# Layer-1 logit path: two of six key chunks formed directly as a maximum on the vector engine, with leaky-ReLU chunk work re-split between vector and scalar engines

A Trainium2 kernel in raw Bass, reviewed for correctness before it was run.

## The reference

~~~python
import numpy as np
import jax
import jax.numpy as jnp
def _softmax(x, axis=-1):
    return jax.nn.softmax(x, axis=axis)
def _gelu(x):
    return jax.nn.gelu(x, approximate=True)
def _silu(x):
    return jax.nn.silu(x)
def _sigmoid(x):
    return jax.nn.sigmoid(x)
def _layernorm(x, axis=-1, eps=1e-05):
    m = jnp.mean(x, axis=axis, keepdims=True)
    v = jnp.var(x, axis=axis, keepdims=True)
    return (x - m) / jnp.sqrt(v + eps)
def _scatter_add(tgt, idx, src, axis=0):
    return tgt.at[idx].add(src)
def _segment_sum(src, seg, n):
    return jax.ops.segment_sum(src, seg, n)
kernel_name = 'mk_adj_resnorm_d2_adj_r2_e3c0b6'
def setup_inputs(seed: int=0):
    np.random.seed(seed)
    _w = jnp.asarray
    def _rec_inputs():
        import jax
        import jax.numpy as jnp
        _gk = jax.random.key(seed)
        x = -0.001003 + 1 * jax.random.normal(jax.random.fold_in(_gk, 1), (6144, 128), jnp.float32)
        _w = (1.0 + jnp.arange(6144, dtype=jnp.float32)) ** (-0.5)
        _w = _w / _w.mean()
        _pij = jnp.clip(0.000325521 * _w[:, None] * _w[None, :], 0.0, 1.0)
        _a = jax.random.uniform(jax.random.fold_in(_gk, 2), (6144, 6144)) < _pij
        adj = _a.astype(jnp.int32)
        return (x, adj)
    x, adj = _rec_inputs()
    def _L0_gnn_setup():
        import jax, jax.numpy as jnp
        import numpy as np
        M = 6144
        N = 6144
        D = 128
        TEMPERATURE = 0.07
        NEG_PAD = jnp.float32(-2 ** 32 + 1)
        key = jax.random.key(seed)
        k1, k2, k3, k4 = jax.random.split(key, 4)
        xx_anchor = jax.random.normal(k1, (M, D), dtype=jnp.float32)
        inp = jax.random.normal(k2, (N, D), dtype=jnp.float32)
        adj = (jax.random.uniform(k3, (M, N)) < 0.002).astype(jnp.int32)
        limit = jnp.sqrt(6.0 / (D + D)).astype(jnp.float32)
        weight = jax.random.uniform(k4, (D, D), minval=-limit, maxval=limit, dtype=jnp.float32)
        return {'xx_anchor': xx_anchor, 'input': inp, 'adj': adj, 'weight': weight}
    _L0_gnn_all = _L0_gnn_setup()
    _L0_gnn_in = {k: v for k, v in _L0_gnn_all.items() if k in ('input', 'weight')}
    del _L0_gnn_all
    def _L1_gnn_setup():
        import jax, jax.numpy as jnp
        import numpy as np
        ALPHA = 0.2
        NEG_BIG = -9000000000000000.0
        key = jax.random.key(seed)
        k1, k2, k3, k4 = jax.random.split(key, 4)
        N, F_IN, F_OUT = (4096, 128, 128)
        h = jax.random.normal(k1, (N, F_IN), dtype=jnp.float32)
        adj = jax.random.randint(k2, (N, N), 0, 2, dtype=jnp.int32)
        W = jax.random.normal(k3, (F_IN, F_OUT), dtype=jnp.float32) * (1.0 / np.sqrt(F_IN))
        a = jax.random.normal(k4, (2 * F_OUT, 1), dtype=jnp.float32) * (1.0 / np.sqrt(2 * F_OUT))
        return {'h': h, 'adj': adj, 'W': W, 'a': a}
    _L1_gnn_all = _L1_gnn_setup()
    _L1_gnn_in = {k: v for k, v in _L1_gnn_all.items() if k in ('W', 'a')}
    del _L1_gnn_all
    return {'x': x, 'adj': adj, 'L0_gnn_input': _L0_gnn_in['input'], 'L0_gnn_weight': _L0_gnn_in['weight'], 'L1_gnn_W': _L1_gnn_in['W'], 'L1_gnn_a': _L1_gnn_in['a']}
def reference(x, adj, L0_gnn_input, L0_gnn_weight, L1_gnn_W, L1_gnn_a):
    import jax
    import jax.numpy as jnp
    def _L0_gnn_ref(xx_anchor, input, adj, weight):
        import jax, jax.numpy as jnp
        import numpy as np
        M = 6144
        N = 6144
        D = 128
        TEMPERATURE = 0.07
        NEG_PAD = jnp.float32(-2 ** 32 + 1)
        anchor_adj = jnp.einsum('md,de,ne->mn', xx_anchor, weight, input)
        scores = jnp.where(adj > 0, anchor_adj, NEG_PAD)
        atten = jax.nn.softmax(scores / TEMPERATURE, axis=1)
        return atten @ input
    def _L1_gnn_ref(h, adj, W, a):
        import jax, jax.numpy as jnp
        import numpy as np
        ALPHA = 0.2
        NEG_BIG = -9000000000000000.0
        Wh = h @ W
        F_out = Wh.shape[1]
        a1 = a[:F_out, 0]
        a2 = a[F_out:, 0]
        e = (Wh @ a1)[:, None] + (Wh @ a2)[None, :]
        e = jnp.where(e >= 0, e, ALPHA * e)
        scores = jnp.where(adj > 0, e, NEG_BIG)
        attention = jax.nn.softmax(scores, axis=1)
        return attention @ Wh
    x = _layernorm(x + _L0_gnn_ref(x, L0_gnn_input, adj, L0_gnn_weight), axis=-1)
    x = _layernorm(x + _L1_gnn_ref(x, adj, L1_gnn_W, L1_gnn_a), axis=-1)
    return x
_drawn_inputs = setup_inputs
def setup_inputs(seed=0):
    import zlib
    import numpy as np
    out = dict(_drawn_inputs(seed))
    spreads = {}
    factors = {}
    for name, (base, spread) in spreads.items():
        noise = np.random.default_rng([zlib.crc32(name.encode()), seed]).standard_normal(out[name].shape)
        drawn = base * np.exp(spread * noise) if base else spread * noise
        out[name] = jnp.asarray(drawn.astype(out[name].dtype))
    for name, factor in factors.items():
        out[name] = (out[name] * factor).astype(out[name].dtype)
    return out
~~~

## The kernel before

This version passed the check below.

~~~python
from contextlib import ExitStack
from math import log
import concourse.bass as bass
from concourse import mybir
P = 128
W_SC = 1024
W_GR = 512
W_PC = 2048
SPLIT = 64.0
Q_SPLIT = 4.0
TEMPERATURE = 0.07
ALPHA = 0.2
EPS = 1e-5
P_SCALE = 4096.0
MASKED = -2.0 ** 100
QK_LEAD = 9
MASK_LEAD = 8
EXP_LEAD = 2
RELU_LEAD = (9, 10)
PV_LAG = 2
F32 = mybir.dt.float32
F16 = mybir.dt.float16
BF16 = mybir.dt.bfloat16
I32 = mybir.dt.int32
ALU = mybir.AluOpType
ACT = mybir.ActivationFunctionType
AX_X = mybir.AxisListType.X
def two_layer_graph_attention(nc, x, adj, inp, w0, w1, a, out):
    N, D = x.shape
    TILES = N // P
    CH = N // W_SC
    GR = N // W_GR
    PC = N // W_PC
    BLK = W_GR // P
    PAIRS = TILES // 2
    S_TOT = TILES * CH
    RING = 2 * CH
    CPP = W_PC // W_SC
    VEC_PIECE = PC - 1
    POOL_L0 = (TILES - 1) * (PC - 1)
    EARLY, EARLY_PARTS = TILES - 4, 4
    EARLY_STEP = 5
    X_PARTS = (0, 4, 24, TILES)
    CHAIN = 9
    OUT_TAKEN = 5
    assert D == P and TILES % 2 == 0
    with ExitStack() as ctx:
        def sb(name, shape, dt):
            return ctx.enter_context(nc.sbuf_tensor(name, shape, dt))
        def sem(name):
            return ctx.enter_context(nc.semaphore(name))
        adj_ring = sb("adj_ring", [P, PC, W_PC], I32)
        mask_ring = sb("mask_ring", [P, PC, W_PC], BF16)
        y = sb("y", [P, RING * W_SC], F32)
        keys = sb("keys", [P, N], F32)
        val = sb("val", [P, TILES, 2 * D], F16)
        qx = sb("qx", [P, TILES, D], F32)
        pt = sb("pt", [P, 4, 2, W_GR], F16)
        xres = sb("xres", [P, 2, D], F32)
        ident = sb("ident", [P, P], F32)
        w0_sb = sb("w0_sb", [P, D], F32)
        w1_sb = sb("w1_sb", [P, D + 1], F32)
        w1t = sb("w1t", [P, D], F32)
        a_sb = sb("a_sb", [P, 2], F32)
        wa2 = sb("wa2", [P, D], F32)
        ones = sb("ones", [P, D], F32)
        wa_sb = sb("wa_sb", [P, 2], F32)
        f1 = sb("f1", [P, TILES], F32)
        cmax = sb("cmax", [P, 2, CH], F32)
        rowmax = sb("rowmax", [P, 2], F32)
        f2_parts = sb("f2_parts", [64, N], F16)
        part_sum = sb("part_sum", [64, P], F16)
        ident_masked = sb("ident_masked", [P, P], BF16)
        ebias = sb("ebias", [P, 2], F32)
        csum = sb("csum", [P, 2, CH], F32)
        rsum = sb("rsum", [P, 2, 4], F32)
        z = sb("z", [P, 2, D], F32)
        stats = sb("stats", [P, nc.vector.BN_STATS_DIM], F32)
        moments = sb("moments", [P, nc.vector.BN_AGGR_DIM], F32)
        row_var = sb("row_var", [P, TILES], F32)
        var = sb("var", [P, TILES], F32)
        std = sb("std", [P, TILES], F32)
        rstd = sb("rstd", [P, TILES], F32)
        ps_s = ctx.enter_context(nc.psum_tensor("ps_s", [P, 2, W_SC], F32))
        ps_t = ctx.enter_context(nc.psum_tensor("ps_t", [P, 2, W_GR], F32))
        ps_o = ctx.enter_context(nc.psum_tensor("ps_o", [P, 2, W_GR], F32))
        in_landed = [sem(f"inp_landed{i}") for i in range(4)]
        x_landed = [sem(f"x_landed{i}") for i in range(3)]
        w0_landed = sem("w0_landed")
        w1_landed = sem("w1_and_a_landed")
        ident_ready = sem("ident_ready")
        vhi_ready = sem("value_high_ready")
        vlo_ready = sem("value_low_ready")
        kt_t = sem("keys_transposed")
        kt_hi = sem("keys_high_ready")
        kt_lo = sem("keys_low_ready")
        xt_t = sem("x_transposed")
        xt_sb = sem("x_transposed_copied")
        q_mm = sem("query_product_ready")
        q_hi = sem("query_high_ready")
        q_lo = sem("query_low_ready")
        adj_landed = [sem(f"adj_landed{i}") for i in range(PC)]
        mask_pool = sem("mask_ready_from_pool")
        mask_vec = sem("mask_ready_from_vector")
        pool_gate = sem("pool_gate")
        vec_gate = sem("vector_gate")
        act_gate = sem("scalar_gate")
        scores_ready = sem("scores_ready")
        masked_ready = sem("masked_ready")
        rowmax_ready = sem("rowmax_ready")
        ebias_ready = sem("exp_bias_ready")
        relu_ready = [sem("relu_ready_from_vector"), sem("relu_ready_from_scalar")]
        bit_ready = sem("no_edge_bit_ready")
        exp_ready = sem("exp_ready")
        transposed = sem("weights_transposed")
        hi_ready = sem("weight_high_ready")
        lo_ready = sem("weight_low_ready")
        pv_done = sem("value_product_done")
        xres_landed = [sem(f"residual_landed{i}") for i in range(2)]
        chain = sem("row_chain")
        var_ready = sem("variance_ready")
        std_ready = sem("std_ready")
        rstd_ready = sem("rstd_ready")
        rows_ready = sem("rows_normalised")
        x1t_t = sem("rows_transposed")
        x1t_sb = sem("rows_transposed_copied")
        w_prep = sem("weight_prep_product")
        w_copy = sem("weight_prep_copied")
        f1_ready = sem("f1_ready")
        wh_mm = sem("wh_product_ready")
        wh_hi = sem("wh_high_ready")
        wh_lo = sem("wh_low_ready")
        f2_mm = sem("f2_product_ready")
        f2_sb = sem("f2_copied")
        f2_hi = sem("f2_high_ready")
        f2_lo = sem("f2_low_ready")
        stored = sem("stored")
        kt_hl = keys[:, :].bitcast(F16).rearrange("p (h n) -> p h n", h=2)
        q_hl = qx[:, :, :].bitcast(F16).rearrange("p t (h m) -> p t h m", h=2)
        in_nat = y[:, N:2 * N].rearrange("p (b d) -> p b d", d=D)
        x1t = y[:, N:2 * N]
        xt_tmp = [pt[:, i, :, :].rearrange("p h n -> p (h n)").bitcast(F32) for i in range(2)]
        x_dram = x.rearrange("(b p) d -> p b d", p=P)
        in_dram = inp.rearrange("(b p) d -> p b d", p=P)
        out_dram = out.rearrange("(b p) d -> p b d", p=P)
        adj_dram = adj.rearrange("(t p) (q n) -> t p q n", p=P, n=W_PC)
        QB = TILES // 4
        CB = W_SC // P
        WHB = 3
        WHG = TILES // WHB
        EP = EARLY // EARLY_PARTS
        row_parts = [slice(i * EP, (i + 1) * EP) for i in range(EARLY_PARTS)] + [slice(EARLY, TILES)]
        def wait(eng, s, value):
            if not (isinstance(value, int) and value <= 0):
                eng.wait_ge(s, value)
        def y_chunk(c):
            return y[:, (c % RING) * W_SC:(c % RING + 1) * W_SC]
        block = ctx.enter_context(nc.Block())
        @block.sync
        def _(sp):
            def adjacency_piece(layer, u, j):
                done = 2 * u + j // PC
                if layer == 0 and isinstance(done, int) and done == 0:
                    pass
                elif layer == 0 and j % PC == VEC_PIECE:
                    sp.wait_ge(mask_vec, PC + done - 1)
                elif layer == 0 and isinstance(done, int) and done == 1:
                    sp.wait_ge(mask_vec, j % PC + 1)
                elif layer == 0:
                    sp.wait_ge(mask_pool, (PC - 1) * (done - 2) + j % PC + 1)
                elif isinstance(u, int) and done == 0:
                    sp.wait_ge(*((mask_vec, PC + TILES - 1) if j == VEC_PIECE else (mask_pool, POOL_L0)))
                else:
                    sp.wait_ge(mask_pool, POOL_L0 + PC * (done - 1) + j % PC + 1)
                sp.dma_start(adj_ring[:, j % PC, :], adj_dram[2 * u + j // PC, :, j % PC, :]
                             ).then_inc(adj_landed[j % PC], 16)
            def adjacency(layer, u, first=0):
                for j in range(first, 2 * PC):
                    adjacency_piece(layer, u, j)
            def quarter(i):
                r = slice(i * QB, (i + 1) * QB)
                sp.dma_start(in_nat[:, r, :], in_dram[:, r, :]).then_inc(in_landed[i], 16)
            def x_part(i):
                r = slice(X_PARTS[i], X_PARTS[i + 1])
                sp.dma_start(qx[:, r, :], x_dram[:, r, :]).then_inc(x_landed[i], 16)
            sp.dma_start(w1_sb[:, 0:D], w1).then_inc(w1_landed, 16)
            for h in range(2):
                sp.dma_start(a_sb[:, h:h + 1], a[h * D:(h + 1) * D, :]).then_inc(w1_landed, 16)
            sp.dma_start(w0_sb[:, :], w0).then_inc(w0_landed, 16)
            x_part(0)
            quarter(0)
            adjacency_piece(0, 0, 0)
            quarter(1)
            adjacency_piece(0, 0, 1)
            quarter(2)
            quarter(3)
            adjacency_piece(0, 0, 2)
            x_part(1)
            x_part(2)
            adjacency(0, 0, PC)
            with sp.Fori(1, PAIRS) as u:
                adjacency(0, u)
            adjacency(1, 0)
            with sp.Fori(1, PAIRS) as u:
                adjacency(1, u)
            for i, r in enumerate(row_parts):
                sp.wait_ge(rows_ready, len(row_parts) + i + 1)
                sp.dma_start(out_dram[:, r, :], qx[:, r, :]).then_inc(stored, 16)
            sp.wait_ge(stored, 16 * len(row_parts))
        @block.gpsimd
        def _(pool):
            nc.gpsimd.memset(ident[:, :], 0.0).then_inc(ident_ready, 1)
            nc.gpsimd.memset(ones[:, :], 1.0).then_inc(ident_ready, 1)
            pool.wait_ge(ident_ready, 2)
            nc.gpsimd.affine_select(out=ident[:, :], in_=ident[:, :], compare_op=ALU.not_equal, fill=1.0, base=0,
                                    pattern=[[-1, P]], channel_multiplier=1).then_inc(ident_ready, 1)
            pool.wait_ge(ident_ready, 3)
            nc.gpsimd.tensor_scalar(ident_masked[:, :], ident[:, :], MASKED, 0.0, ALU.mult, ALU.add).then_inc(ident_ready, 1)
            nc.gpsimd.memset(part_sum[:, :], 0.0).then_inc(ident_ready, 1)
            pool.wait_ge(ident_ready, 5)
            for part in range(2):
                nc.gpsimd.memset(part_sum[32 * part:32 * part + 1, :], 1.0).then_inc(ident_ready, 1)
                pool.wait_ge(ident_ready, 6 + part)
            def masks(u):
                for j in range(2 * PC):
                    if j % PC == VEC_PIECE or (isinstance(u, int) and j < PC):
                        continue
                    t, c = 2 * u + j // PC, j % PC
                    m = mask_ring[:, c, :]
                    pool.wait_ge(adj_landed[c], 16 * (t + 1))
                    wait(pool, masked_ready, CH * (t - 1) + CPP * (c + 1))
                    pool.sem_inc(pool_gate, 1)
                    nc.gpsimd.tensor_scalar(m, adj_ring[:, c, :], 0.0, None, ALU.is_le).then_inc(bit_ready, 1)
                    pool.wait_ge(bit_ready, (PC - 1) * (t - 1) + c + 1)
                    pool.sem_inc(pool_gate, 1)
                    nc.gpsimd.tensor_scalar(m, m, MASKED, 0.0, ALU.mult, ALU.add).then_inc(mask_pool, 1)
            def bits(u):
                for j in range(2 * PC):
                    t, c = 2 * u + j // PC, j % PC
                    pool.wait_ge(adj_landed[c], 16 * (TILES + t + 1))
                    if isinstance(u, int) and t == 0:
                        pool.wait_ge(masked_ready, S_TOT - CH + CPP * (c + 1))
                    else:
                        pool.wait_ge(scores_ready, S_TOT + CH * (t - 1) + CPP * (c + 1))
                    pool.sem_inc(pool_gate, 1)
                    nc.gpsimd.tensor_scalar(mask_ring[:, c, :], adj_ring[:, c, :], 0.0, None, ALU.is_le
                                            ).then_inc(mask_pool, 1)
            masks(0)
            with pool.Fori(1, PAIRS) as u:
                masks(u)
            bits(0)
            with pool.Fori(1, PAIRS) as u:
                bits(u)
        @block.tensor
        def _(pe):
            def four_transposes(dst, src, g):
                for b in range(BLK):
                    last = nc.tensor.transpose(dst[:, b * P:(b + 1) * P], src[:, g * W_GR + b * P:g * W_GR + (b + 1) * P],
                                               ident[:, :])
                return last
            def qk_half(n, i, h, tile):
                bank = ps_s[:, i % 2, h * W_GR:(h + 1) * W_GR]
                cols = slice((i % CH) * W_SC + h * W_GR, (i % CH) * W_SC + (h + 1) * W_GR)
                if h == 0:
                    wait(pe, masked_ready, n - 1)
                qh = q_hl[:, bass.ds(tile, 1), 0, :].rearrange("p o m -> p (o m)")
                ql = q_hl[:, bass.ds(tile, 1), 1, :].rearrange("p o m -> p (o m)")
                nc.tensor.matmul(bank, qh, kt_hl[:, 0, cols], start=True, stop=False)
                nc.tensor.matmul(bank, qh, kt_hl[:, 1, cols], start=False, stop=False)
                last = nc.tensor.matmul(bank, ql, kt_hl[:, 0, cols], start=False, stop=True)
                if h == 1:
                    last.then_inc(scores_ready, 1)
            def logit_half(n, i, h, tile):
                bank = ps_s[:, i % 2, h * W_GR:(h + 1) * W_GR]
                c = i % CH
                cols = slice(c * W_SC + h * W_GR, c * W_SC + (h + 1) * W_GR)
                piece, at = c // CPP, (c % CPP) * W_SC + h * W_GR
                if h == 0:
                    pe.wait_ge(masked_ready, n - 1)
                    pe.wait_ge(mask_pool, POOL_L0 + (tile - TILES) * PC + piece + 1)
                nc.tensor.matmul(bank, ident_masked[:, :], mask_ring[:, piece, at:at + W_GR], start=True, stop=False)
                last = nc.tensor.matmul(bank, part_sum[:, :], f2_parts[:, cols], start=False, stop=True)
                if h == 1:
                    last.then_inc(scores_ready, 1)
            def value_product(k, i):
                pe.wait_ge(lo_ready, k + 1)
                first, fin = i % GR == 0, i % GR == GR - 1
                o = ps_o[:, (i // GR) % 2, 0:2 * D]
                for b in range(BLK):
                    v = val[:, (i % GR) * BLK + b, :]
                    nc.tensor.matmul(o, pt[:, i % 4, 0, b * P:(b + 1) * P], v, start=first and b == 0, stop=False)
                    last = nc.tensor.matmul(o[:, 0:D], pt[:, i % 4, 1, b * P:(b + 1) * P], v[:, 0:D], start=False,
                                            stop=fin and b == BLK - 1)
                last.then_inc(pv_done, 1)
            def body(layer, u, first, last):
                s0, k0 = layer * S_TOT + RING * u, 2 * (layer * S_TOT + RING * u)
                for i in range(RING):
                    for h in range(2):
                        if not (last and i + QK_LEAD >= RING):
                            ahead = qk_half if layer == 0 else logit_half
                            ahead(s0 + i + QK_LEAD, i + QK_LEAD, h, layer * TILES + 2 * u + (i + QK_LEAD) // CH)
                        g = 2 * i + h
                        pe.wait_ge(exp_ready, s0 + i + 1)
                        wait(pe, lo_ready, k0 + g - 1)
                        four_transposes(ps_t[:, g % 2, :], y[:, :], g).then_inc(transposed, 1)
                        if not (first and g < PV_LAG):
                            j = (g - PV_LAG) % (2 * GR)
                            if j % GR == 0:
                                wait(pe, chain, CHAIN * (layer * TILES + 2 * u + (g - PV_LAG) // GR - 2) + OUT_TAKEN)
                            value_product(k0 + g - PV_LAG, j)
            pe.wait_ge(ident_ready, 3)
            pe.wait_ge(w1_landed, 48)
            nc.tensor.transpose(ps_s[:, 0, 0:P], w1_sb[:, 0:D], ident[:, :]).then_inc(w_prep, 1)
            pe.wait_ge(w_copy, 1)
            nc.tensor.matmul(ps_s[:, 0, W_GR:W_GR + 2], w1t[:, :], a_sb[:, :], start=True, stop=True).then_inc(w_prep, 1)
            x_flat = qx[:, :, :].rearrange("p t d -> p (t d)")
            def x_transposes(g):
                pe.wait_ge(x_landed[sum(g * BLK >= b for b in X_PARTS[1:])], 16)
                wait(pe, xt_sb, g)
                four_transposes(ps_o[:, 0, :], x_flat, g).then_inc(xt_t, 1)
            def query_product(g):
                pe.wait_ge(xt_sb, g + 1)
                if g >= 3:
                    pe.wait_ge(q_lo, g - 1)
                bank = ps_o[:, 1, :] if g == 0 else ps_t[:, g % 2, :]
                nc.tensor.matmul(bank, w0_sb[:, :], xt_tmp[g % 2], start=True, stop=True).then_inc(q_mm, 1)
            pe.wait_ge(w0_landed, 16)
            x_transposes(0)
            query_product(0)
            for g in range(GR + 2):
                if g < GR:
                    pe.wait_ge(in_landed[g * BLK // QB], 16)
                    if g >= 2:
                        pe.wait_ge(kt_lo, g - 1)
                    four_transposes(ps_t[:, g % 2, :], y[:, N:2 * N], g).then_inc(kt_t, 1)
                if g >= 2:
                    if g == 2:
                        pe.wait_ge(w_copy, 2)
                        pe.wait_ge(q_lo, 1)
                    pe.wait_ge(kt_lo, g - 1)
                    qk_half((g - 2) // 2, (g - 2) // 2, g % 2, 0)
            ahead = [(n, h) for n in range(CH, QK_LEAD) for h in range(2)]
            x_transposes(1)
            for g in range(1, GR):
                if g < GR - 1:
                    x_transposes(g + 1)
                query_product(g)
                if g >= 4 and ahead:
                    n, h = ahead.pop(0)
                    qk_half(n, n, h, 1)
            pe.wait_ge(q_lo, GR)
            body(0, 0, True, False)
            with pe.Fori(1, PAIRS - 1) as u:
                body(0, u, False, False)
            body(0, PAIRS - 1, False, True)
            for j in range(2 * GR - PV_LAG, 2 * GR):
                value_product(2 * S_TOT - 2 * GR + j, j)
            def row_transposes(g):
                pe.wait_ge(rows_ready, (g + 1) * BLK // EP + 1 if (g + 1) * BLK < EARLY else
                           EARLY_PARTS + ((g + 1) * BLK > EARLY))
                if g >= 2:
                    pe.wait_ge(x1t_sb, g - 1)
                four_transposes(ps_t[:, g % 2, :], x_flat, g).then_inc(x1t_t, 1)
            def wh_product(g):
                if g >= 2:
                    pe.wait_ge(wh_lo, g - 1)
                for b in range(WHB):
                    t = g * WHB + b
                    last = nc.tensor.matmul(ps_o[:, g % 2, b * (D + 1):(b + 1) * (D + 1)], x1t[:, t * P:(t + 1) * P],
                                            w1_sb[:, :], start=b == 0, stop=b == WHB - 1)
                last.then_inc(wh_mm, 1)
            row_transposes(0)
            for g in range(GR):
                if g < GR - 1:
                    row_transposes(g + 1)
                pe.wait_ge(x1t_sb, g + 1)
                if g >= 2:
                    pe.wait_ge(f2_sb, g - 1)
                nc.tensor.matmul(ps_o[:, g % 2, :], wa2[:, :], x1t[:, g * W_GR:(g + 1) * W_GR],
                                 start=True, stop=True).then_inc(f2_mm, 1)
            pe.wait_ge(ident_ready, 7)
            pe.wait_ge(f2_sb, GR)
            for g in range(WHG):
                wh_product(g)
                if g < GR:
                    n, h = g // 2, g % 2
                    if h == 0:
                        pe.wait_ge(f2_lo, -(-(n + 1) * W_SC // (N // 4)))
                    logit_half(S_TOT + n, n, h, TILES)
            for n in range(CH, QK_LEAD):
                for h in range(2):
                    logit_half(S_TOT + n, n, h, TILES + n // CH)
            pe.wait_ge(wh_lo, WHG)
            body(1, 0, True, False)
            with pe.Fori(1, PAIRS - 1) as u:
                body(1, u, False, False)
            body(1, PAIRS - 1, False, True)
            for j in range(2 * GR - PV_LAG, 2 * GR):
                value_product(4 * S_TOT - 2 * GR + j, j)
        @block.scalar
        def _(act):
            act.wait_ge(w_prep, 1)
            nc.scalar.activation(w1t[:, :], ps_s[:, 0, 0:P], ACT.Copy).then_inc(w_copy, 1)
            def x_copy(g):
                act.wait_ge(xt_t, g + 1)
                wait(act, q_mm, g - 1)
                nc.scalar.activation(xt_tmp[g % 2], ps_o[:, 0, :], ACT.Copy).then_inc(xt_sb, 1)
            def query_high(g):
                act.wait_ge(q_mm, g + 1)
                bank = ps_o[:, 1, :] if g == 0 else ps_t[:, g % 2, :]
                nc.scalar.activation(q_hl[:, g * BLK:(g + 1) * BLK, 0, :], bank.rearrange("p (t m) -> p t m", m=P),
                                     ACT.Copy, scale=Q_SPLIT / TEMPERATURE).then_inc(q_hi, 1)
            x_copy(0)
            query_high(0)
            for g in range(GR):
                act.wait_ge(kt_t, g + 1)
                nc.scalar.activation(kt_hl[:, 0, g * W_GR:(g + 1) * W_GR], ps_t[:, g % 2, :], ACT.Copy, scale=SPLIT
                                     ).then_inc(kt_hi, 1)
                if g % 2 == 1:
                    c = slice(g // 2 * CB, (g // 2 + 1) * CB)
                    nc.scalar.activation(val[:, c, 0:D], in_nat[:, c, :], ACT.Copy, scale=SPLIT).then_inc(vhi_ready, 1)
            x_copy(1)
            def high(k, i):
                act.wait_ge(transposed, k + 1)
                wait(act, pv_done, k - 3)
                nc.scalar.activation(pt[:, i % 4, 0, :], ps_t[:, i % 2, :], ACT.Copy).then_inc(hi_ready, 1)
            def exponential(layer, n, i, tile):
                slot = (i // CH) % 2
                if i % CH == 0:
                    act.wait_ge(rowmax_ready, tile + 1)
                    nc.scalar.activation(ebias[:, slot:slot + 1], rowmax[:, slot:slot + 1], ACT.Copy, bias=log(P_SCALE),
                                         scale=-1.0 / (SPLIT * Q_SPLIT) if layer == 0 else -1.0).then_inc(ebias_ready, 1)
                    act.wait_ge(ebias_ready, tile + 1)
                nc.scalar.activation(y_chunk(i), y_chunk(i), ACT.Exp, bias=ebias[:, slot:slot + 1],
                                     scale=1.0 / (SPLIT * Q_SPLIT) if layer == 0 else 1.0,
                                     accum_out=csum[:, slot, i % CH:i % CH + 1]).then_inc(exp_ready, 1)
            def rectify(n, i, tile):
                act.wait_ge(transposed, 2 * (n - RING + 1))
                act.sem_inc(act_gate, 1)
                nc.scalar.activation(y_chunk(i), keys[:, (i % CH) * W_SC:(i % CH + 1) * W_SC], ACT.Relu,
                                     bias=f1[:, bass.ds(tile, 1)]).then_inc(relu_ready[1], 1)
            def residual(tile, slot):
                wait(act, chain, CHAIN * (tile - 2) + OUT_TAKEN)
                act.dma_start(xres[:, slot, :], x_dram[:, bass.ds(tile, 1), :].rearrange("p o d -> p (o d)")
                              ).then_inc(xres_landed[slot], 16)
            def deviation(part):
                act.wait_ge(var_ready, part + 1)
                r = slice(0, EARLY) if part % 2 == 0 else slice(EARLY, TILES)
                nc.scalar.activation(std[:, r], var[:, r], ACT.Sqrt).then_inc(std_ready, 1)
            def body(layer, u, last):
                s0 = layer * S_TOT + RING * u
                for i in range(RING):
                    high(2 * (s0 + i), 2 * i)
                    if layer == 0 and i % CH == 3:
                        residual(2 * u + i // CH, i // CH)
                    if not (last and i + EXP_LEAD >= RING):
                        exponential(layer, s0 + i + EXP_LEAD, i + EXP_LEAD, layer * TILES + 2 * u + (i + EXP_LEAD) // CH)
                    high(2 * (s0 + i) + 1, 2 * i + 1)
                    if last and i == EARLY_STEP:
                        deviation(2 * layer)
                    r = i + RELU_LEAD[1]
                    if layer == 1 and r % 2 == 1 and not (last and r >= RING):
                        rectify(s0 + r, r, 2 * u + r // CH)
            for g in range(1, GR):
                if g < GR - 1:
                    x_copy(g + 1)
                query_high(g)
                if g in (6, 8):
                    n = (g - 6) // 2
                    exponential(0, n, n, 0)
            body(0, 0, False)
            with act.Fori(1, PAIRS - 1) as u:
                body(0, u, False)
            body(0, PAIRS - 1, True)
            deviation(1)
            def f2_copy(g):
                act.wait_ge(f2_mm, g + 1)
                nc.scalar.activation(keys[:, g * W_GR:(g + 1) * W_GR], ps_o[:, g % 2, :], ACT.Copy, scale=1.0 - ALPHA
                                     ).then_inc(f2_sb, 1)
                if (g + 1) % (GR // 4) == 0:
                    act.wait_ge(f2_sb, g + 1)
                    q = slice((g + 1 - GR // 4) * W_GR, (g + 1) * W_GR)
                    nc.scalar.activation(f2_parts[:, q], keys[0:64, q], ACT.Copy, scale=ALPHA / (1.0 - ALPHA)
                                         ).then_inc(f2_hi, 1)
            for g in range(GR):
                act.wait_ge(x1t_t, g + 1)
                nc.scalar.activation(x1t[:, g * W_GR:(g + 1) * W_GR], ps_t[:, g % 2, :], ACT.Copy).then_inc(x1t_sb, 1)
                if g >= 1:
                    f2_copy(g - 1)
            f2_copy(GR - 1)
            for g in range(WHG):
                act.wait_ge(wh_mm, g + 1)
                wh = ps_o[:, g % 2, 0:WHB * (D + 1)].rearrange("p (b d) -> p b d", b=WHB)
                nc.scalar.activation(f1[:, g * WHB:(g + 1) * WHB], wh[:, :, D], ACT.Copy, scale=1.0 - ALPHA
                                     ).then_inc(f1_ready, 1)
                nc.scalar.activation(val[:, g * WHB:(g + 1) * WHB, 0:D], wh[:, :, 0:D], ACT.Copy, scale=SPLIT
                                     ).then_inc(wh_hi, 1)
                if g in (0, 2, 6):
                    n = (0, 2, 6).index(g) * 2 + 1
                    act.wait_ge(f1_ready, 1)
                    rectify(S_TOT + n, n, 0)
            act.wait_ge(f1_ready, WHG)
            for n in range(CH + 1, RELU_LEAD[1], 2):
                rectify(S_TOT + n, n, n // CH)
            for n in range(EXP_LEAD):
                exponential(1, S_TOT + n, n, TILES)
            body(1, 0, False)
            with act.Fori(1, PAIRS - 1) as u:
                body(1, u, False)
            body(1, PAIRS - 1, True)
            deviation(3)
        @block.vector
        def _(dve):
            dve.wait_ge(w_prep, 2)
            nc.vector.tensor_copy(w1_sb[:, D:D + 1], ps_s[:, 0, W_GR:W_GR + 1])
            nc.vector.tensor_copy(wa_sb[:, :], ps_s[:, 0, W_GR:W_GR + 2]).then_inc(w_copy, 1)
            dve.wait_ge(w_copy, 2)
            dve.wait_ge(ident_ready, 2)
            nc.vector.tensor_scalar(wa2[:, :], ones[:, :], wa_sb[:, 1:2], None, ALU.mult).then_inc(w_copy, 1)
            def query_low(g):
                dve.wait_ge(q_hi, g + 1)
                bank = ps_o[:, 1, :] if g == 0 else ps_t[:, g % 2, :]
                nc.vector.scalar_tensor_tensor(
                    out=q_hl[:, g * BLK:(g + 1) * BLK, 1, :], in0=bank.rearrange("p (t m) -> p t m", m=P),
                    scalar=Q_SPLIT / TEMPERATURE, in1=q_hl[:, g * BLK:(g + 1) * BLK, 0, :], op0=ALU.mult,
                    op1=ALU.subtract).then_inc(q_lo, 1)
            def key_low(g):
                dve.wait_ge(kt_hi, g + 1)
                nc.vector.scalar_tensor_tensor(out=kt_hl[:, 1, g * W_GR:(g + 1) * W_GR], in0=ps_t[:, g % 2, :], scalar=SPLIT,
                                               in1=kt_hl[:, 0, g * W_GR:(g + 1) * W_GR], op0=ALU.mult,
                                               op1=ALU.subtract).then_inc(kt_lo, 1)
            def value_low(c):
                dve.wait_ge(vhi_ready, c + 1)
                b = slice(c * CB, (c + 1) * CB)
                nc.vector.scalar_tensor_tensor(out=val[:, b, D:2 * D], in0=in_nat[:, b, :], scalar=SPLIT,
                                               in1=val[:, b, 0:D], op0=ALU.mult, op1=ALU.subtract
                                               ).then_inc(vlo_ready, 1)
            def mask_chunk(layer, n, i, tile):
                c, slot, piece = i % CH, (i // CH) % 2, (i % CH) // CPP
                m = mask_ring[:, piece, (c % CPP) * W_SC:(c % CPP + 1) * W_SC]
                dve.wait_ge(scores_ready, n + 1)
                if layer == 0:
                    if isinstance(tile, int) and tile == 0:
                        dve.wait_ge(mask_vec, piece + 1)
                    elif piece == VEC_PIECE:
                        dve.wait_ge(mask_vec, PC + tile)
                    elif c % CPP == 0:
                        dve.wait_ge(mask_pool, (tile - 1) * (PC - 1) + piece + 1)
                    wait(dve, transposed, 2 * (n - RING + 1))
                    add = m
                else:
                    dve.wait_ge(relu_ready[i % 2], RING // 2 * (tile - TILES - i // CH) // 2 + i // 2 + 1)
                    add = y_chunk(i)
                dve.sem_inc(vec_gate, 1)
                nc.vector.tensor_tensor_reduce(out=y_chunk(i), in0=ps_s[:, i % 2, :], in1=add, scale=1.0, scalar=-3.0e38,
                                               op0=ALU.add, op1=ALU.max, accum_out=cmax[:, slot, c:c + 1]
                                               ).then_inc(masked_ready, 1)
                if c == CH - 1:
                    dve.wait_ge(masked_ready, n + 1)
                    nc.vector.reduce_max(rowmax[:, slot:slot + 1], cmax[:, slot, :], AX_X).then_inc(rowmax_ready, 1)
            def mask_piece(tile, piece=VEC_PIECE):
                dve.wait_ge(adj_landed[piece], 16 * (tile + 1))
                wait(dve, masked_ready, CH * tile)
                nc.vector.tensor_scalar(mask_ring[:, piece, :], adj_ring[:, piece, :], 0.0, MASKED, ALU.is_le,
                                        ALU.mult).then_inc(mask_vec, 1)
            def rectify(n, i, tile):
                dve.wait_ge(transposed, 2 * (n - RING + 1))
                nc.vector.tensor_scalar(y_chunk(i), keys[:, (i % CH) * W_SC:(i % CH + 1) * W_SC], f1[:, bass.ds(tile, 1)],
                                        0.0, ALU.add, ALU.max).then_inc(relu_ready[0], 1)
            def low(k, i):
                dve.wait_ge(hi_ready, k + 1)
                nc.vector.tensor_tensor(pt[:, i % 4, 1, :], ps_t[:, i % 2, :], pt[:, i % 4, 0, :], ALU.subtract
                                        ).then_inc(lo_ready, 1)
            def rows(layer, t, slot, part):
                at = layer * TILES + t
                dve.wait_ge(*((exp_ready, CH * (at + 1)) if part == 0 else (chain, CHAIN * at + part)))
                row = qx[:, bass.ds(t, 1), :].rearrange("p o d -> p (o d)")
                if part == 0:
                    nc.vector.reduce_sum(rsum[:, slot, 0:1], csum[:, slot, :], AX_X).then_inc(chain, 1)
                elif part == 1:
                    nc.vector.tensor_scalar(rsum[:, slot, 1:2], rsum[:, slot, 0:1], SPLIT, None, ALU.mult).then_inc(chain, 1)
                elif part == 2:
                    nc.vector.reciprocal(rsum[:, slot, 2:3], rsum[:, slot, 1:2]).then_inc(chain, 1)
                elif part == 3:
                    dve.wait_ge(pv_done, GR * (at + 1))
                    if layer == 0:
                        dve.wait_ge(xres_landed[slot], (t - slot) * 8 + 16)
                    res = xres[:, slot, :] if layer == 0 else row
                    nc.vector.scalar_tensor_tensor(out=z[:, 0, :], in0=ps_o[:, slot, 0:D], scalar=rsum[:, slot, 2:3],
                                                   in1=res, op0=ALU.mult, op1=ALU.add).then_inc(chain, 1)
                elif part == 4:
                    nc.vector.scalar_tensor_tensor(out=z[:, 1, :], in0=ps_o[:, slot, D:2 * D], scalar=rsum[:, slot, 2:3],
                                                   in1=z[:, 0, :], op0=ALU.mult, op1=ALU.add).then_inc(chain, 1)
                elif part == 5:
                    nc.vector.bn_stats(stats[:, :], z[:, 1, :]).then_inc(chain, 1)
                elif part == 6:
                    dve.sem_inc(vec_gate, 1)
                    nc.vector.bn_aggr(moments[:, :], stats[:, :]).then_inc(chain, 1)
                elif part == 7:
                    nc.vector.tensor_scalar(row, z[:, 1, :], moments[:, 0:1], None, ALU.subtract).then_inc(chain, 1)
                    nc.vector.tensor_copy(row_var[:, bass.ds(t, 1)], moments[:, 1:2]).then_inc(chain, 1)
            def body(layer, u, first, last):
                s0, t0 = layer * S_TOT + RING * u, layer * TILES + 2 * u
                for i in range(RING):
                    if not (last and i + MASK_LEAD >= RING):
                        if layer == 0 and (i + MASK_LEAD) % CH == 1:
                            mask_piece(2 * u + (i + MASK_LEAD) // CH)
                        mask_chunk(layer, s0 + i + MASK_LEAD, i + MASK_LEAD, t0 + (i + MASK_LEAD) // CH)
                    low(2 * (s0 + i), 2 * i)
                    r = i + RELU_LEAD[0]
                    if layer == 1 and r % 2 == 0 and not (last and r >= RING):
                        rectify(s0 + r, r, 2 * u + r // CH)
                    if not (first and i < CH) and 1 <= i % CH <= 4:
                        for part in (2 * (i % CH) - 2, 2 * (i % CH) - 1):
                            rows(layer, 2 * u + i // CH - 1, (i // CH + 1) % 2, part)
                            if part % 2 == 0:
                                low(2 * (s0 + i) + 1, 2 * i + 1)
                    else:
                        low(2 * (s0 + i) + 1, 2 * i + 1)
                    if last and i == EARLY_STEP:
                        variance(2 * layer)
                    elif last and i == EARLY_STEP + 1:
                        inverse_deviation(2 * layer)
                    if last and EARLY_STEP < i <= EARLY_STEP + EARLY_PARTS:
                        normalise(2 * layer, i - EARLY_STEP - 1)
            def variance(part):
                r = slice(0, EARLY) if part % 2 == 0 else slice(EARLY, TILES)
                dve.wait_ge(chain, CHAIN * (part // 2 * TILES + r.stop))
                wait(dve, std_ready, part)
                nc.vector.tensor_scalar(var[:, r], row_var[:, r], EPS, None, ALU.add).then_inc(var_ready, 1)
            def inverse_deviation(part):
                r = slice(0, EARLY) if part % 2 == 0 else slice(EARLY, TILES)
                dve.wait_ge(std_ready, part + 1)
                nc.vector.reciprocal(rstd[:, r], std[:, r]).then_inc(rstd_ready, 1)
            def normalise(part, i):
                r = row_parts[i]
                dve.wait_ge(rstd_ready, part + 1)
                nc.vector.tensor_tensor(qx[:, r, :], qx[:, r, :],
                                        rstd[:, r].unsqueeze(2).to_broadcast([P, r.stop - r.start, D]),
                                        ALU.mult).then_inc(rows_ready, 1)
            def last_rows(layer):
                for part in range(CHAIN - 1):
                    rows(layer, TILES - 1, 1, part)
                variance(2 * layer + 1)
                inverse_deviation(2 * layer + 1)
                normalise(2 * layer + 1, EARLY_PARTS)
            def start_chunk(n):
                if n < CH and n % CPP == 0:
                    mask_piece(0, n // CPP)
                elif n == CH + 1:
                    mask_piece(1)
                mask_chunk(0, n, n, n // CH)
            query_low(0)
            for g in range(GR):
                key_low(g)
                if g % 2 == 1 and g >= 3:
                    start_chunk((g - 3) // 2)
            start_chunk(CH - 1)
            for g in range(1, GR):
                query_low(g)
                if g <= CH:
                    value_low(g - 1)
                if g == 8:
                    dve.wait_ge(vlo_ready, CH)
                if g in (8, 10):
                    start_chunk(CH + (g - 8) // 2)
            body(0, 0, True, False)
            with dve.Fori(1, PAIRS - 1) as u:
                body(0, u, False, False)
            body(0, PAIRS - 1, False, True)
            last_rows(0)
            for q in range(4):
                dve.wait_ge(f2_hi, q + 1)
                c = slice(q * (N // 4), (q + 1) * (N // 4))
                nc.vector.scalar_tensor_tensor(out=f2_parts[32:64, c], in0=keys[32:64, c], scalar=ALPHA / (1.0 - ALPHA),
                                               in1=f2_parts[32:64, c], op0=ALU.mult, op1=ALU.subtract).then_inc(f2_lo, 1)
            dve.wait_ge(f1_ready, 1)
            for n in range(0, CH, 2):
                rectify(S_TOT + n, n, 0)
            for g in range(WHG):
                dve.wait_ge(wh_hi, g + 1)
                wh = ps_o[:, g % 2, 0:WHB * (D + 1)].rearrange("p (b d) -> p b d", b=WHB)
                v = val[:, g * WHB:(g + 1) * WHB, :]
                nc.vector.scalar_tensor_tensor(out=v[:, :, D:2 * D], in0=wh[:, :, 0:D], scalar=SPLIT, in1=v[:, :, 0:D],
                                               op0=ALU.mult, op1=ALU.subtract).then_inc(wh_lo, 1)
                if g % 2 == 1 and g < GR:
                    mask_chunk(1, S_TOT + g // 2, g // 2, TILES)
            for n in range(CH, RELU_LEAD[0], 2):
                rectify(S_TOT + n, n, n // CH)
            for n in range(CH, MASK_LEAD):
                mask_chunk(1, S_TOT + n, n, TILES + n // CH)
            body(1, 0, True, False)
            with dve.Fori(1, PAIRS - 1) as u:
                body(1, u, False, False)
            body(1, PAIRS - 1, False, True)
            last_rows(1)
_INS = ['x', 'adj', 'L0_gnn_input', 'L0_gnn_weight', 'L1_gnn_W', 'L1_gnn_a']
def kernel(**inputs):
    import numpy as _np
    import concourse.bacc as _bacc
    from concourse import mybir as _mybir
    from concourse.bass_utils import run_bass_kernel_spmd as _run
    nc = _bacc.Bacc("TRN2", target_bir_lowering=False, num_devices=1)
    arrays, args = {}, []
    for name in _INS:
        arr = _np.ascontiguousarray(inputs[name])
        arrays[f"in_{name}_dram"] = arr
        args.append(nc.dram_tensor(f"in_{name}_dram", arr.shape, _mybir.dt.from_np(arr.dtype), kind="ExternalInput").ap())
    shape = inputs['x'].shape
    out = nc.dram_tensor("out_0_dram", shape, _mybir.dt.from_np(_np.dtype('float32')), kind="ExternalOutput").ap()
    two_layer_graph_attention(nc, *args, out)
    r = _run(nc, [arrays], core_ids=[0])
    return r.results[0]["out_0_dram"]
~~~

## The change

In layer 1 the logit, less the row constant ALPHA·f1, equals max((1−ALPHA)·f1 + f2, ALPHA·f2). For the chunks in `DIRECT` the vector engine now forms that in one `scalar_tensor_tensor` from an unscaled f2 and a stored `f2_fifth`, so the tensor engine needs only the mask matmul there. The other four chunks keep the rectified part plus the two-piece fp16 f2 product, and the scalar engine makes all of them. Waits, prologues and the f2 split are re-indexed through `MAKER` and `SUMMED`.

~~~diff
--- before.py
+++ after.py
@@ -16,8 +16,10 @@
 QK_LEAD = 9
 MASK_LEAD = 8
 EXP_LEAD = 2
 RELU_LEAD = (9, 10)
+DIRECT = (0, 3)
+RELU_VEC = ()
 PV_LAG = 2
 F32 = mybir.dt.float32
 F16 = mybir.dt.float16
 BF16 = mybir.dt.bfloat16
@@ -35,8 +37,10 @@
     PAIRS = TILES // 2
     S_TOT = TILES * CH
     RING = 2 * CH
     CPP = W_PC // W_SC
+    MAKER = [0 if i % CH in DIRECT or i in RELU_VEC else 1 for i in range(RING)]
+    SUMMED = [c for c in range(CH) if c not in DIRECT]
     VEC_PIECE = PC - 1
     POOL_L0 = (TILES - 1) * (PC - 1)
     EARLY, EARLY_PARTS = TILES - 4, 4
     EARLY_STEP = 5
@@ -52,8 +56,9 @@
         adj_ring = sb("adj_ring", [P, PC, W_PC], I32)
         mask_ring = sb("mask_ring", [P, PC, W_PC], BF16)
         y = sb("y", [P, RING * W_SC], F32)
         keys = sb("keys", [P, N], F32)
+        f2_fifth = sb("f2_fifth", [P, len(DIRECT), W_SC], F32)
         val = sb("val", [P, TILES, 2 * D], F16)
         qx = sb("qx", [P, TILES, D], F32)
         pt = sb("pt", [P, 4, 2, W_GR], F16)
         xres = sb("xres", [P, 2, D], F32)
@@ -108,9 +113,10 @@
         scores_ready = sem("scores_ready")
         masked_ready = sem("masked_ready")
         rowmax_ready = sem("rowmax_ready")
         ebias_ready = sem("exp_bias_ready")
-        relu_ready = [sem("relu_ready_from_vector"), sem("relu_ready_from_scalar")]
+        relu_ready = [sem("logit_part_ready_from_vector"), sem("logit_part_ready_from_scalar")]
+        fifth_ready = sem("f2_fifth_ready")
         bit_ready = sem("no_edge_bit_ready")
         exp_ready = sem("exp_ready")
         transposed = sem("weights_transposed")
         hi_ready = sem("weight_high_ready")
@@ -277,10 +283,12 @@
                 piece, at = c // CPP, (c % CPP) * W_SC + h * W_GR
                 if h == 0:
                     pe.wait_ge(masked_ready, n - 1)
                     pe.wait_ge(mask_pool, POOL_L0 + (tile - TILES) * PC + piece + 1)
-                nc.tensor.matmul(bank, ident_masked[:, :], mask_ring[:, piece, at:at + W_GR], start=True, stop=False)
-                last = nc.tensor.matmul(bank, part_sum[:, :], f2_parts[:, cols], start=False, stop=True)
+                last = nc.tensor.matmul(bank, ident_masked[:, :], mask_ring[:, piece, at:at + W_GR], start=True,
+                                        stop=c in DIRECT)
+                if c not in DIRECT:
+                    last = nc.tensor.matmul(bank, part_sum[:, :], f2_parts[:, cols], start=False, stop=True)
                 if h == 1:
                     last.then_inc(scores_ready, 1)
             def value_product(k, i):
                 pe.wait_ge(lo_ready, k + 1)
@@ -383,10 +391,10 @@
             for g in range(WHG):
                 wh_product(g)
                 if g < GR:
                     n, h = g // 2, g % 2
-                    if h == 0:
-                        pe.wait_ge(f2_lo, -(-(n + 1) * W_SC // (N // 4)))
+                    if h == 0 and n in SUMMED:
+                        pe.wait_ge(f2_lo, SUMMED.index(n) + 1)
                     logit_half(S_TOT + n, n, h, TILES)
             for n in range(CH, QK_LEAD):
                 for h in range(2):
                     logit_half(S_TOT + n, n, h, TILES + n // CH)
@@ -458,9 +466,9 @@
                     high(2 * (s0 + i) + 1, 2 * i + 1)
                     if last and i == EARLY_STEP:
                         deviation(2 * layer)
                     r = i + RELU_LEAD[1]
-                    if layer == 1 and r % 2 == 1 and not (last and r >= RING):
+                    if layer == 1 and MAKER[r % RING] == 1 and not (last and r >= RING):
                         rectify(s0 + r, r, 2 * u + r // CH)
             for g in range(1, GR):
                 if g < GR - 1:
                     x_copy(g + 1)
@@ -473,36 +481,39 @@
                 body(0, u, False)
             body(0, PAIRS - 1, True)
             deviation(1)
             def f2_copy(g):
+                c = g * W_GR // W_SC
                 act.wait_ge(f2_mm, g + 1)
-                nc.scalar.activation(keys[:, g * W_GR:(g + 1) * W_GR], ps_o[:, g % 2, :], ACT.Copy, scale=1.0 - ALPHA
-                                     ).then_inc(f2_sb, 1)
-                if (g + 1) % (GR // 4) == 0:
+                nc.scalar.activation(keys[:, g * W_GR:(g + 1) * W_GR], ps_o[:, g % 2, :], ACT.Copy,
+                                     scale=1.0 if c in DIRECT else 1.0 - ALPHA).then_inc(f2_sb, 1)
+                if c in SUMMED and (g + 1) * W_GR == (c + 1) * W_SC:
                     act.wait_ge(f2_sb, g + 1)
-                    q = slice((g + 1 - GR // 4) * W_GR, (g + 1) * W_GR)
+                    q = slice(c * W_SC, (c + 1) * W_SC)
                     nc.scalar.activation(f2_parts[:, q], keys[0:64, q], ACT.Copy, scale=ALPHA / (1.0 - ALPHA)
                                          ).then_inc(f2_hi, 1)
             for g in range(GR):
                 act.wait_ge(x1t_t, g + 1)
                 nc.scalar.activation(x1t[:, g * W_GR:(g + 1) * W_GR], ps_t[:, g % 2, :], ACT.Copy).then_inc(x1t_sb, 1)
                 if g >= 1:
                     f2_copy(g - 1)
             f2_copy(GR - 1)
+            own = [n for n in range(CH) if MAKER[n] == 1]
             for g in range(WHG):
                 act.wait_ge(wh_mm, g + 1)
                 wh = ps_o[:, g % 2, 0:WHB * (D + 1)].rearrange("p (b d) -> p b d", b=WHB)
                 nc.scalar.activation(f1[:, g * WHB:(g + 1) * WHB], wh[:, :, D], ACT.Copy, scale=1.0 - ALPHA
                                      ).then_inc(f1_ready, 1)
                 nc.scalar.activation(val[:, g * WHB:(g + 1) * WHB, 0:D], wh[:, :, 0:D], ACT.Copy, scale=SPLIT
                                      ).then_inc(wh_hi, 1)
-                if g in (0, 2, 6):
-                    n = (0, 2, 6).index(g) * 2 + 1
+                if g % 2 == 0 and g // 2 < len(own):
+                    n = own[g // 2]
                     act.wait_ge(f1_ready, 1)
                     rectify(S_TOT + n, n, 0)
             act.wait_ge(f1_ready, WHG)
-            for n in range(CH + 1, RELU_LEAD[1], 2):
-                rectify(S_TOT + n, n, n // CH)
+            for n in range(CH, RELU_LEAD[1]):
+                if MAKER[n] == 1:
+                    rectify(S_TOT + n, n, n // CH)
             for n in range(EXP_LEAD):
                 exponential(1, S_TOT + n, n, TILES)
             body(1, 0, False)
             with act.Fori(1, PAIRS - 1) as u:
@@ -548,9 +559,11 @@
                         dve.wait_ge(mask_pool, (tile - 1) * (PC - 1) + piece + 1)
                     wait(dve, transposed, 2 * (n - RING + 1))
                     add = m
                 else:
-                    dve.wait_ge(relu_ready[i % 2], RING // 2 * (tile - TILES - i // CH) // 2 + i // 2 + 1)
+                    maker, at = MAKER[i % RING], i % RING
+                    dve.wait_ge(relu_ready[maker], MAKER.count(maker) * (tile - TILES - i // CH) // 2
+                                + MAKER.count(maker) * (i // RING) + MAKER[:at + 1].count(maker))
                     add = y_chunk(i)
                 dve.sem_inc(vec_gate, 1)
                 nc.vector.tensor_tensor_reduce(out=y_chunk(i), in0=ps_s[:, i % 2, :], in1=add, scale=1.0, scalar=-3.0e38,
                                                op0=ALU.add, op1=ALU.max, accum_out=cmax[:, slot, c:c + 1]
@@ -563,11 +576,18 @@
                 wait(dve, masked_ready, CH * tile)
                 nc.vector.tensor_scalar(mask_ring[:, piece, :], adj_ring[:, piece, :], 0.0, MASKED, ALU.is_le,
                                         ALU.mult).then_inc(mask_vec, 1)
             def rectify(n, i, tile):
+                c = i % CH
+                f2 = keys[:, c * W_SC:(c + 1) * W_SC]
                 dve.wait_ge(transposed, 2 * (n - RING + 1))
-                nc.vector.tensor_scalar(y_chunk(i), keys[:, (i % CH) * W_SC:(i % CH + 1) * W_SC], f1[:, bass.ds(tile, 1)],
-                                        0.0, ALU.add, ALU.max).then_inc(relu_ready[0], 1)
+                if c in DIRECT:
+                    nc.vector.scalar_tensor_tensor(out=y_chunk(i), in0=f2, scalar=f1[:, bass.ds(tile, 1)],
+                                                   in1=f2_fifth[:, DIRECT.index(c), :], op0=ALU.add, op1=ALU.max
+                                                   ).then_inc(relu_ready[0], 1)
+                else:
+                    nc.vector.tensor_scalar(y_chunk(i), f2, f1[:, bass.ds(tile, 1)], 0.0, ALU.add, ALU.max
+                                            ).then_inc(relu_ready[0], 1)
             def low(k, i):
                 dve.wait_ge(hi_ready, k + 1)
                 nc.vector.tensor_tensor(pt[:, i % 4, 1, :], ps_t[:, i % 2, :], pt[:, i % 4, 0, :], ALU.subtract
                                         ).then_inc(lo_ready, 1)
@@ -607,9 +627,9 @@
                             mask_piece(2 * u + (i + MASK_LEAD) // CH)
                         mask_chunk(layer, s0 + i + MASK_LEAD, i + MASK_LEAD, t0 + (i + MASK_LEAD) // CH)
                     low(2 * (s0 + i), 2 * i)
                     r = i + RELU_LEAD[0]
-                    if layer == 1 and r % 2 == 0 and not (last and r >= RING):
+                    if layer == 1 and MAKER[r % RING] == 0 and not (last and r >= RING):
                         rectify(s0 + r, r, 2 * u + r // CH)
                     if not (first and i < CH) and 1 <= i % CH <= 4:
                         for part in (2 * (i % CH) - 2, 2 * (i % CH) - 1):
                             rows(layer, 2 * u + i // CH - 1, (i // CH + 1) % 2, part)
@@ -668,26 +688,35 @@
             with dve.Fori(1, PAIRS - 1) as u:
                 body(0, u, False, False)
             body(0, PAIRS - 1, False, True)
             last_rows(0)
-            for q in range(4):
-                dve.wait_ge(f2_hi, q + 1)
-                c = slice(q * (N // 4), (q + 1) * (N // 4))
-                nc.vector.scalar_tensor_tensor(out=f2_parts[32:64, c], in0=keys[32:64, c], scalar=ALPHA / (1.0 - ALPHA),
-                                               in1=f2_parts[32:64, c], op0=ALU.mult, op1=ALU.subtract).then_inc(f2_lo, 1)
+            for c in range(CH):
+                q = slice(c * W_SC, (c + 1) * W_SC)
+                if c in DIRECT:
+                    dve.wait_ge(f2_sb, (c + 1) * W_SC // W_GR)
+                    nc.vector.tensor_scalar(f2_fifth[:, DIRECT.index(c), :], keys[:, q], ALPHA, None, ALU.mult
+                                            ).then_inc(fifth_ready, 1)
+                else:
+                    dve.wait_ge(f2_hi, SUMMED.index(c) + 1)
+                    nc.vector.scalar_tensor_tensor(out=f2_parts[32:64, q], in0=keys[32:64, q], scalar=ALPHA / (1.0 - ALPHA),
+                                                   in1=f2_parts[32:64, q], op0=ALU.mult, op1=ALU.subtract
+                                                   ).then_inc(f2_lo, 1)
             dve.wait_ge(f1_ready, 1)
-            for n in range(0, CH, 2):
-                rectify(S_TOT + n, n, 0)
+            dve.wait_ge(fifth_ready, len(DIRECT))
+            for n in range(CH):
+                if MAKER[n] == 0:
+                    rectify(S_TOT + n, n, 0)
             for g in range(WHG):
                 dve.wait_ge(wh_hi, g + 1)
                 wh = ps_o[:, g % 2, 0:WHB * (D + 1)].rearrange("p (b d) -> p b d", b=WHB)
                 v = val[:, g * WHB:(g + 1) * WHB, :]
                 nc.vector.scalar_tensor_tensor(out=v[:, :, D:2 * D], in0=wh[:, :, 0:D], scalar=SPLIT, in1=v[:, :, 0:D],
                                                op0=ALU.mult, op1=ALU.subtract).then_inc(wh_lo, 1)
                 if g % 2 == 1 and g < GR:
                     mask_chunk(1, S_TOT + g // 2, g // 2, TILES)
-            for n in range(CH, RELU_LEAD[0], 2):
-                rectify(S_TOT + n, n, n // CH)
+            for n in range(CH, RELU_LEAD[0]):
+                if MAKER[n] == 0:
+                    rectify(S_TOT + n, n, n // CH)
             for n in range(CH, MASK_LEAD):
                 mask_chunk(1, S_TOT + n, n, TILES + n // CH)
             body(1, 0, True, False)
             with dve.Fori(1, PAIRS - 1) as u:
~~~

## The check

The check is the build for the chip, then a run in the instruction-level simulator with its race detector on. The run must end, and the outputs must be finite and agree with the reference within bounds. The ways it can end:

A. it passes
B. a data race: two accesses to the same memory (SBUF, PSUM or DRAM) that nothing orders, a PSUM bank conflict among them
C. a semaphore race: a wait that different increments can meet, or an increment or clear that is not ordered with a wait and can change what the wait sees
D. deadlock or hang: instructions wait on each other for ever, whether the build finds the cycle, the simulator stops, or the run times out
E. NaN or inf turns up in an output or on the way
F. wrong values: finite, but they differ from the reference by more than the check allows
G. a read of memory that was never written or still holds another tile's data, or an access out of bounds
H. the build refuses the kernel: no space, an operand or instruction that the hardware rules do not allow, or a check of the builder such as low-precision accumulation
I. the chip stops the program with an error

## The review, before the run

Constants: TILES=48, CH=6, RING=12, GR=12, S_TOT=288. `MAKER` is [0,1,1,0,1,1,0,1,1,0,1,1], so 4 vector and 8 scalar chunks per trip. `SUMMED` is [1,2,4,5].

**Algebra.** max(e, αe) − αf1 = max((1−α)f1 + f2, αf2). `f1` already carries 1−α. `keys` has scale 1.0 in direct chunks, and `f2_fifth` is ALPHA·keys. Summed chunks give relu(0.8(f1+f2)) + 0.2·f2, which drops the same row constant, so one softmax can mix the two kinds. A row with no edge still becomes a uniform −2^100.

**`relu_ready` counts.** Inside the loop `tile - TILES - i // CH` is 2u, so the wait is 4u or 8u, plus a full count when i ≥ 12, plus the prefix count.
- Vector order is 0, 3 and 6 in the prologue, then r=9, 12, 15, 18 at steps 0, 3, 6, 9.
- Scalar order is 1, 2, 4, 5 (g=0, 2, 4, 6), then 7, 8, then r=10, 11, 13, 14, 16, 17, 19, 20.
- Neither list has a gap or a repeat at a trip boundary.
- Spot checks: chunk 6 waits for 3, chunk 7 for 5, chunk 8 for 6, and chunk 12 for 4u+5. All match.
- Each semaphore has one incrementing engine.

**Progress.** `mask_chunk(i+8)` at vector step i needs a vector chunk from step i−1 or a scalar chunk from scalar step i−2. The scalar step may first need `rowmax_ready`, which vector step i−3 completes. In the wh loop, chunks 1, 2, 4 and 5 are masked at g=3, 5, 9, 11 and made at g=0, 2, 4, 6. No cycle appears.

**Slots of `y`.** Both `rectify` functions wait `transposed` ≥ 2(n−RING+1). Chunks 6 to 11 alias `x1t`. Scalar writes 7 and 8 only after `act.wait_ge(f1_ready, WHG)`, which implies every wh product is done. Vector writes 6 after its wait for `wh_hi` 16. Chunk 8 moving to scalar and 9 to vector keeps that order.

**`keys`, `f2_fifth`, `f2_parts`.** The vector engine waits `f2_sb` ≥ 2 for c=0 and ≥ 8 for c=3, then `fifth_ready` ≥ 2 before any direct rectify. `f2_hi` and `f2_lo` each count 1 to 4 in `SUMMED` order. The tensor engine waits `SUMMED.index(n) + 1` for n=1, 2, 4, 5, so all four pieces are ordered before the body. Direct columns of `f2_parts` are never written, and no matmul reads them. Scalar's own `rectify` reads of `keys` follow its wait for `f2_sb` 12 at g=11, because chunk 5 is summed.

**PSUM.** A direct half issues one matmul with `start=True, stop=True` over its whole bank and carries the `scores_ready` increment at h=1. The count stays one per chunk. Reuse of `ps_s` is still held by `masked_ready` ≥ n−1. Pool's overwrite of `mask_ring` still waits on `scores_ready`, which now follows the only matmul reading that mask. Dropping the `f2_lo` wait for n=0 and 3 loses no other needed order: `mask_pool`, `ident_ready` and `masked_ready` remain.

**Space.** The new buffer is 8 KiB per partition. The total is about 195,200 bytes, under the roughly 208 KiB that the Trainium skill's SBUF page gives as usable. There are about 61 semaphores.

**Operands.** All three SBUF inputs of the new instruction start at partition 0, so the skill's vector-engine rule on differing start quadrants does not apply. Shapes are [128,1024] fp32 throughout, and the scalar is a [P,1] column.

**Least trusted place.** `scalar=f1[:, bass.ds(tile, 1)]` is a register-addressed scalar on `scalar_tensor_tensor`, together with a register-valued wait. The earlier kernel used such a scalar on `tensor_scalar`, and a register-addressed `in1` on `scalar_tensor_tensor` in `rows`. The combination is new but each part has a precedent. A refusal by the build is the main remaining risk.

Chances: A 89%, B 2%, C 1%, D 2%, E 0.5%, F 2%, G 0.5%, H 2.5%, I 0.5%.
Forecast: A

## The result

The version passed the check.

## Which parts matter

Each of these was run through the same check:

- the change without its part at lines 503 to 569 (from `for n in range(CH + 1, RELU_LEAD[1], 2):`) of the kernel before: deadlocked ("DeadlockException: Deadlock detected! / simulate(): machine quiescent with 48 timeline(s) still parked — deadlock: /   core 0 I-2280: parked on DeviceAcquire { device: Engine { engine: PE, component: WAIT_STAGE }, role: OTHER, parts: DeviceParts { mask: 65535, mode: 0 } }")
- the change without its part at lines 611 to 689 (from `if layer == 1 and r % 2 == 0 and not (last and r >= RING):`) of the kernel before: read memory that it had not written, or went out of bounds ("RuntimeError: Attempt to read data for sbuf tensor f2_parts (id: 26) accessed memory that's partially uninitialized")

## Why

**Order of logit parts.** Vector makes 4 chunks per trip and scalar makes 8. `mask_chunk` therefore waits on `relu_ready[maker]` for full trips plus `MAKER[:at + 1].count(maker)`. By count, vector makes 0, 3, 6, then 9, 12, 15, 18 in each looped trip. Scalar makes 1, 2, 4, 5, 7, 8, then 10, 11, 13, 14, 16, 17, 19, 20. Each such total equals the number of chunks that engine has made up to and including the one wanted, so by count every wait can be met and none passes early.

The first left-out run restores three things: the old parity wait, the old vector `rectify`, and the old scalar prologue loop. It deadlocks, and a hand trace finds where.
- The old wait is `relu_ready[i % 2]` against `i // 2 + 1`. In code order, the waiter is `mask_chunk(1, S_TOT + g // 2, g // 2, TILES)` at g=9 in vector's `WHG` loop. It handles chunk 4 and needs `relu_ready[0]` at 3.
- Only vector increments `relu_ready[0]`, and it has made chunks 0 and 3. Its third increment is chunk 6, in the `range(CH, RELU_LEAD[0])` loop that comes after the `WHG` loop. Vector waits on its own later instruction.
- `wh_lo` has then reached 10. The tensor engine stops at `wh_product(12)`, which needs 11, and scalar stops waiting for `wh_mm` 13.

The message names a PE instruction and no semaphore. It fits this trace but does not prove it.

**Unwritten columns of `f2_parts`.** Scalar writes only the columns of `SUMMED` chunks, so columns 0 to 1023 and 3072 to 4095 are never written. Two readers must avoid them.
- The vector loop does so by branching on `if c in DIRECT` and working one chunk at a time.
- The tensor engine does so with `if c not in DIRECT`.

The second left-out run restores the old quarter loop, among other lines. Its first pass waits for `f2_hi` 1, which now means chunk 1 is written. It then reads columns 0 to 1535, of which the first 1024 hold nothing. The tool reports `f2_parts` as "partially uninitialized", which fits exactly. Dropping only the tensor engine's guard should expose the same columns to a matmul: not run.

**`f2_fifth` and `keys`.** Vector waits for `f2_sb` 2 and 8 before scaling the two direct chunks. It then runs `dve.wait_ge(fifth_ready, len(DIRECT))` before any direct `rectify`. Without that wait no semaphore would order vector's writes of `f2_fifth` before its reads in the first direct `rectify` calls: not run.

**Algebra.** With `f1` carrying 1−ALPHA, a direct chunk gives max((1−ALPHA)·f1 + f2, ALPHA·f2). A summed chunk gives the rectified part plus ALPHA·f2. Both equal the leaky logit less the same row constant, so one softmax may mix them. This needs `scale=1.0 if c in DIRECT else 1.0 - ALPHA` in `f2_copy`. Keeping 1−ALPHA everywhere would build without complaint and give wrong logits in two of six chunks: not run.

**PSUM.** A direct half has one matmul, so it both opens and closes the group: `stop=c in DIRECT`. Reassigning `last` keeps the `scores_ready` increment on the final matmul, once per chunk.

**Reuse of `y`.** Both `rectify` functions keep the `transposed` wait. Chunks 6 to 8, which lie over `x1t`, are written only after all wh products: scalar waits for `f1_ready` 16, and vector writes chunk 6 after `wh_hi` 16.

**Not settled.** Each left-out run removes several edits at once, so no single line is isolated by a run. Other values of `DIRECT`, a non-empty `RELU_VEC`, the numeric margin and any gain in speed are not shown.

## On a chip

No chip run is shown. The Trainium skill's SBUF page says a VectorE instruction with two SBUF inputs contends with a GpSimd instruction that reads SBUF; the new `scalar_tensor_tensor` is one, and `bits` on Pool reads SBUF, so the time on a chip is open. The semaphore order argued here rests on the code and does not depend on that timing.

## The review in hindsight

The forecast was right. The deciding step was the `relu_ready` section, which listed both engines' production order and checked chunks 6, 7, 8 and 12 against the wait. The first left-out run breaks at exactly that wait, by hand trace.

The line "Direct columns of `f2_parts` are never written, and no matmul reads them" found the other sensitive fact but named only one of the two readers. The second left-out run fails through the other one, the vector engine's split loop. The review covered that loop through its `f2_sb` waits and its remark that `f2_hi` and `f2_lo` count in `SUMMED` order, not through the `f2_parts` columns it reads. Saying that the loop's `if c in DIRECT` branch skips the same columns would have closed it.

The review placed least trust in the operands of the new instruction, and the build accepted them. Both left-out runs fail in bookkeeping instead, which the review had checked for the first and only in part for the second.

## What to carry to other kernels

When work is re-split between two producers, list the order in which each one makes its items, prologue included, and compare every consumer wait with that list; a leftover parity formula can make an engine wait on its own later instruction. When a buffer is no longer filled everywhere, find every reader on every engine and check that each skips the unfilled ranges. A regrouped increment also changes what an old count means: `f2_hi` at 1 no longer covered the first columns.
